# A change to a kernel

A Trainium2 kernel in raw Bass. Each change is traced through the code before it is run; then its result is given, and at the end why.

## The inputs

The reference program's inputs, by name, type and shape:

~~~text
x: float32 [64, 256, 256]
ctx_768: float32 [64, 120, 192]
L0_xattn_Wq: float32 [256, 256]
L0_xattn_Wk: float32 [192, 256]
L0_xattn_Wv: float32 [192, 256]
L0_xattn_Wo: float32 [256, 256]
L0_xattn_bo: float32 [256]
L0_ffn_ln1_g: float32 [256]
L0_ffn_ln1_b: float32 [256]
L0_ffn_w1: float32 [1024, 256]
L0_ffn_b1: float32 [1024]
L0_ffn_ln2_g: float32 [1024]
L0_ffn_ln2_b: float32 [1024]
L0_ffn_w2: float32 [256, 1024]
L0_ffn_b2: float32 [256]
~~~

## The kernel

This version passes the check below. Parts that the changes do not touch are left out, as marked.

~~~python
from contextlib import ExitStack
import numpy as np
import concourse.bass as bass
from concourse import mybir
P = 128
ALU = mybir.AluOpType
ACT = mybir.ActivationFunctionType
AX = mybir.AxisListType
F32 = mybir.dt.float32
F16 = mybir.dt.float16
BF16 = mybir.dt.bfloat16
HEADS = 8
LN_EPS = 1e-5
QMAX = 127.0
CLIP = 1e-5
MAGIC = 12582912.0
HALF_ONE = 1536.0
MAGIC_H = MAGIC + float(0x6600)
def live(b, n):
    return not isinstance(b, int) or 0 <= b < n
def after(eng, sem, count):
    if not (isinstance(count, int) and count <= 0):
        eng.wait_ge(sem, count)
def steps(eng, first, last, skew_first, skew_last, body, unroll=2, aside={}):
    skew_last -= (skew_last - skew_first) % unroll
    for i in range(first, skew_first):
        body(i, i % unroll)
        if i in aside:
            aside[i]()
    with eng.Fori(skew_first, skew_last - unroll + 1, unroll) as i:
        for n in range(unroll):
            body(i + n, n)
    for i in range(skew_last, last):
        body(i, i % unroll)
        if i in aside:
            aside[i]()
def xattn_ffn(nc, KV, x, x_t, ctx_t_in, wq, wk, wv, wo, bo, ln1_g, ln1_b, w1, b1, ln2_g, ln2_b, w2, b2, out):
    NB, ROWS, D = x.shape
    KP = ctx_t_in.shape[3]
    F = w1.shape[2]
    T = ROWS // P
    C = D // P
    FC = F // P
    HD = D // HEADS
    HC = HEADS // C
    HALF = P // 2
# ... lines 47 to 52 stand in the diff
        def sb(name, shape, dt=F32, scope=ctx):
            return scope.enter_context(nc.sbuf_tensor(name, shape, dt))
        def sem(name):
            return ctx.enter_context(nc.semaphore(name))
        banks = ctx.enter_context(nc.psum_tensor("banks", [P, 8, 512], F32))
        bank = [banks[:, n, :] for n in range(4)]
        pair_a = banks[:, 4:6, :]
        pair_b = banks[:, 6:8, :]
        ident_h = sb("ident_h", [P, P], F16)
# ... lines 62 to 72 left out
        neg_half = sb("neg_half", [P, 2 * T])
        w1_t = sb("w1_t", [P, C, F], BF16)
        w2_t = sb("w2_t", [P, FC, D], BF16)
# ... lines 76 to 85 left out
        h_dq = sb("h_dq", [P, NB, T])
# ... lines 87 to 110 left out
        w_out_done = sem("w_out_done")
# ... lines 112 to 141 left out
        on_done = sem("on_done")
        y_ps = sem("y_ps")
        xr_done = sem("xr_done")
        x1_done = sem("x1_done")
# ... lines 146 to 198 left out
        w2_sum = sb("w2_sum", [P, D], BF16)
        neg_one = sb("neg_one", [P, P], F16)
# ... lines 201 to 211 stand in the diff
        h_res2 = sb("h_res2", [P, NB, T])
        table = sb("table", [P, 1])
        gains_loaded = sem("gains_loaded")
        w2_summed = sem("w2_summed")
# ... lines 216 to 222 left out
        u_ps = sem("u_ps")
        gelu_done = sem("gelu_done")
        gnm_done = sem("gnm_done")
        ssq_done = sem("ssq_done")
        gve_done = sem("gve_done")
        gr_done = sem("gr_done")
        g_centred = sem("g_centred")
# ... lines 230 to 237 stand in the diff
        gt_done = sem("gt_done")
        y2_ps = sem("y2_ps")
        out_done = sem("out_done")
        stored = [sem(f"stored{r}") for r in range(4)]
        last_max = sem("last_max")
        last_inv = sem("last_inv")
        last_qs = sem("last_qs")
        last_quant = sem("last_quant")
        last_y = sem("last_y")
# ... lines 247 to 259 left out
        b1_cols = sb("b1_cols", [P, F // P], scope=early_mem)
        b1_part = sb("b1_part", [P, 3, F // P], BF16, scope=early_mem)
        wq_sb = sb("wq_sb", [P, C, D], scope=early_mem)
        r_diag = sb("r_diag", [P, P, T], scope=early_mem)
        early_mem.close()
        ffn_mem = ctx.enter_context(ExitStack())
# ... lines 266 to 273 stand in the diff
        k_t = sb("k_t", [P, 2, C, KP], scope=late_mem)
        v_sb = sb("v_sb", [KV, 4, D], scope=late_mem)
# ... lines 276 to 298 stand in the diff
        FFN_L0, FFN_L1, FFN_END = 8, NB - 3, NB + 3
        N_CONST = 7
# ... lines 301 to 304 left out
        with nc.Block() as block:
            @block.sync
            def _(sp):
                def load_rows():
                    for dst, src in ((g1_bc, ln1_g), (b1n_bc, ln1_b), (b2_bc, b2)):
                        sp.dma_start(dst[:, :], src.rearrange("(a n) -> a n", a=1).to_broadcast([P, D])).then_inc(rows_load, 16)
# ... lines 311 to 347 left out
                def attn(i, n):
# ... lines 349 to 368 left out
                    if live(b, NB):
                        after(sp, x1_stored[r], (b - r) * 4)
                        sp.dma_start(xr[:, r, :, :], x[b].rearrange("(t p) n -> p t n", p=P)).then_inc(xr_loaded[r], 16)
                    b, r = i - 4, n
                    if live(b, NB):
                        sp.wait_ge(b2_done, b + 1)
                        sp.dma_start(out[b].rearrange("(t p) n -> p t n", p=P), xr[:, r, :, :]).then_inc(x1_stored[r], 16)
# ... lines 376 to 380 left out
                steps(sp, A0, NB + 5, L0, L1, attn, 4, aside)
# ... lines 382 to 387 stand in the diff
                for n, b in enumerate((NB - 2, NB - 1)):
                    for t in range(T):
                        store_last(b, t, n * T + t + 1)
                sp.wait_ge(last_stored, 16 * 2 * T)
            @block.gpsimd
            def _(pool):
# ... lines 394 to 398 left out
                for m, value in ((neg_half, -0.5), (eps_t, LN_EPS), (inv_d3, 1.0 / D ** 3),
                                 (var_mul, (1.0 + LN_EPS) / D), (var_add, LN_EPS * LN_EPS)):
                    pool.memset(m[:, :], value).then_inc(s_const, 1)
                pool.memset(head_map[:, :, :, :], 0.0).then_inc(s_map, 1)
# ... lines 403 to 409 stand in the diff
                    m, part = n // 2, n % 2
                    raw = (w1_raw, w2_raw)[m][:, :, :].rearrange("p a n -> p (a n)")[:, part * C * F // 2:(part + 1) * C * F // 2]
                    return m, raw
                def round_weight(n):
# ... lines 414 to 416 left out
                    pool.tensor_scalar(raw, raw, w_inv[:, m:m + 1], MAGIC, ALU.mult, ALU.add).then_inc(w_rounded, 1)
# ... lines 418 to 458 left out
                def quantise(b, r):
                    q = r % 2
                    pool.wait_ge(h_scaled, b + 1)
                    pool.tensor_copy(h_dq[:, b, :], h_cl[:, q, :])
                    for t in range(T):
                        last = pool.tensor_scalar(h[:, r, t, :], h[:, r, t, :], h_qs[:, q, t:t + 1], MAGIC,
                                                  ALU.mult, ALU.add)
                    last.then_inc(hq_done, 1)
# ... lines 467 to 505 left out
                def store(b, r):
                    pool.wait_ge(out_done, b * T + T)
                    pool.dma_start(out[b].rearrange("(t p) n -> p t n", p=P), res[:, r, :, :],
                                   accum_op=ALU.add).then_inc(stored[r], 16)
# ... lines 510 to 540 stand in the diff
                    pool.tensor_tensor(f_r[:, m % 2, :], f_ve[:, m % 2, :], neg_half[:, 0:T], ALU.pow).then_inc(f_r_done, 1)
# ... lines 542 to 577 stand in the diff
                    pool.wait_ge(stored[r], NB * 4 if r < 2 else NB * 4 - 16)
            @block.vector
            def _(dve):
                dve.memset(ones[:, :], 1.0).then_inc(s_const, 1)
                dve.memset(neg_one[:, :], -HALF_ONE).then_inc(s_const, 1)
# ... lines 583 to 586 left out
                for c in range(C):
                    dve.scalar_tensor_tensor(out=wq_c[:, c, :], in0=bank[1][:, 0:D], scalar=-1.0 / D, in1=wq_sb[:, c, :],
                                             op0=ALU.mult, op1=ALU.add).then_inc(wq_centred, 1)
# ... lines 590 to 661 left out
                def attn(i, n):
# ... lines 663 to 704 left out
                    if live(b, NB):
# ... lines 706 to 711 left out
                        dve.tensor_tensor(q_t[:, p, :, :].rearrange("p m (t n) -> p m t n", t=T),
                                          q_p.rearrange("p m (t n) -> p m t n", t=T),
                                          r_bc[:, p, :].rearrange("p (n t) -> p t n", t=T).unsqueeze(1).to_broadcast([P, C, T, P]),
                                          ALU.mult).then_inc(q_done, 1)
# ... lines 716 to 754 stand in the diff
                    for t in range(T):
                        last = dve.bn_stats(f_st[:, p, t, :], xr[:, r, t, :])
                    last.then_inc(x1_stats, 1)
                    dve.wait_ge(x1_stats, b - NB + 3)
                    for t in range(T):
                        last = dve.bn_aggr(f_mv[:, p, t, :], f_st[:, p, t, :])
                    last.then_inc(x1_aggr, 1)
                    dve.wait_ge(x1_aggr, b - NB + 3)
                    dve.tensor_scalar(f_ve[:, p, :], f_mv[:, p, :, 1], 1.0 + LN_EPS, LN_EPS * LN_EPS,
                                      ALU.mult, ALU.add).then_inc(last_ve, 1)
# ... lines 765 to 772 left out
                def affine_h(b, r, between=None):
# ... lines 774 to 788 left out
                    dve.tensor_scalar(h_cl[:, p, :], h_max[:, p, :], CLIP, 1.0 / QMAX,
                                      ALU.max, ALU.mult).then_inc(h_clipped, 1)
                    dve.wait_ge(h_clipped, b + 1)
                    dve.reciprocal(h_qs[:, p, :], h_cl[:, p, :]).then_inc(h_scaled, 1)
# ... lines 793 to 797 left out
                statistics(NB - 2, 2)
# ... lines 799 to 837 stand in the diff
                dve.wait_ge(b2_done, NB)
                dve.wait_ge(stored[2], (NB - 4) * 4)
# ... lines 840 to 850 stand in the diff
                act.dma_start(wq_sb[:, :, :], wq.rearrange("(c p) n -> p c n", p=P)).then_inc(wq_load, 16)
# ... lines 852 to 855 left out
                def place_weight(n):
                    m, part = n // 2, n % 2
# ... lines 858 to 878 left out
                def cast_rows(b, r):
                    act.wait_ge(hq_done, b + 1)
                    after(act, turned[r], (b - r) * 4)
                    act.activation(hq[:, r, :, :], h[:, r, :, :], ACT.Copy, bias=-MAGIC).then_inc(hq_cast, 1)
# ... lines 883 to 916 left out
                def attn(i, n):
# ... lines 918 to 928 left out
                    if live(b, NB):
                        after(act, r_chain, 2 * b - 3)
                        act.wait_ge(x_loaded[p], (b - p) * 8 + 16)
                        for t in range(T):
                            act.activation(x_sq[:, p, t, :], x_in[:, p, t, :], ACT.Copy,
                                           accum_out=x_sum[:, p, t:t + 1]).then_inc(x_summed, 1)
                        for t in range(T):
                            act.wait_ge(x_summed, b * T + t + 1)
                            act.activation(x_sq[:, p, t, :], x_in[:, p, t, :], ACT.Square, scale=-float(D),
                                           bias=x_sum[:, p, t:t + 1], accum_out=x_dev[:, p, t:t + 1]).then_inc(x_ssq, 1)
                    if isinstance(i, int) and i == NB - 1:
                        bias_turned(0, 0)
                    if live(i, NB) and not (isinstance(i, int) and i == 0):
# ... lines 942 to 1008 stand in the diff
                aside[NB - 2] = copy_weight_sum
                steps(act, A0, NB, L0, L1, attn, 4, aside)
                logarithms(NB - 1)
# ... lines 1012 to 1043 stand in the diff
                def strip(j):
                    return slice(32 * j, 32 * j + 32)
                pe.wait_ge(s_const, N_CONST)
                pe.wait_ge(wq_load, 16)
                for c in range(C):
                    last = pe.matmul(bank[1][:, 0:D], ones[:, :], wq_sb[:, c, :], start=(c == 0), stop=(c == C - 1))
                last.then_inc(wq_sum, 1)
# ... lines 1051 to 1063 left out
                def sum_weights():
# ... lines 1065 to 1068 left out
                    for f in range(FC):
                        last = pe.matmul(w2s_p, ident_b[:, :], w2_t[:, f, :], start=(f == 0), stop=(f == FC - 1))
                    last.then_inc(w2s_ps, 1)
                aside = {-2: row_maps, 0: last_loads, W_STEP + 12: sum_magnitudes}
                def rows_up(b, n):
                    pe.wait_ge(bt_done, b + 2 - n % 2)
# ... lines 1075 to 1093 stand in the diff
                        for c in range(C):
                            pe.matmul(u_p[t][:, cols], h_t[:, 0, t * C + c, :], w1_t[:, c, cols],
                                      start=(c == 0), stop=False, skip_group_check=True)
                    for m in range(F // 512):
                        cols = slice(m * 512, (m + 1) * 512)
                        last = pe.matmul(u_p[t][:, cols], bias_st[32 * t:32 * t + NBIAS, 0, :],
                                         bias_mov[32 * t:32 * t + NBIAS, cols], start=False, stop=True, skip_group_check=True)
                    last.then_inc(u_ps, 1)
                def turn_bias(b):
# ... lines 1103 to 1145 stand in the diff
                    pe.wait_ge(k_done, b + 1)
                    for c in range(C):
                        for j in range(HC):
                            last = pe.matmul(sc_p[:, j, c, :], k_t[strip(j), p, c, :], q_t[strip(j), p, c, :],
                                             start=(c == 0), stop=False, skip_group_check=True)
                    last.then_inc(raw_ps, 1)
                def turn_first_minima():
                    pe.wait_ge(max_done, 1)
                    pe.transpose(nmt_first_p, nm_part[:, :, :].rearrange("p j n -> p (j n)"), ident_h[:, :]).then_inc(nmt_ps, 1)
# ... lines 1155 to 1278 left out
                steps(pe, A0, NB, L0, L1, attn, 4, aside)
                pe.wait_ge(probs_done, 4 * NB)
                sums(NB - 1, 1)
                values(NB - 1, 3)
                first_rows_up(1)
# ... lines 1284 to 1292 stand in the diff
                for r in range(4):
# ... lines 1294 to 1316 stand in the diff
def laid_out(inputs):
    a = {name: np.asarray(v) for name, v in inputs.items()}
# ... lines 1319 to 1342 left out
~~~

## The check

Each version is built for the chip and then run in the instruction-level simulator with its race detector on. The run must end, and the outputs must be finite and agree with the reference within bounds. A version can fail by a data race, a semaphore race, a deadlock, NaN or inf, wrong values, a read of memory that it has not written, or a refusal by the build. The simulator fills memory that was never written with NaN and refuses most reads of bytes that still belong to an earlier tile.

## Change 1, to the kernel above

~~~diff
--- before.py
+++ after.py
@@ -47,6 +47,7 @@
     RB = ROWS // 32
     SCALE = float(HD) ** -0.5
     NBIAS = 6
+    PART = 256
     b1_rows = nc.dram_tensor("b1_rows", [NBIAS, F], BF16, kind="Internal").ap()
     r_rows = nc.dram_tensor("r_rows", [NB, ROWS], F32, kind="Internal").ap()
     with ExitStack() as ctx:
@@ -201,11 +202,12 @@
         g_sum = sb("g_sum", [P, 2, T])
         g_nm = sb("g_nm", [P, 2, T])
         g_ssq = sb("g_ssq", [P, 2, T])
-        g_ve = sb("g_ve", [P, 2, T])
-        g_r = sb("g_r", [P, 2, T])
+        g_vm = sb("g_vm", [P, 2, 2 * T])
+        g_rq = sb("g_rq", [P, 2, 2 * T])
+        powers = sb("powers", [P, 2 * T])
         g_max = sb("g_max", [P, 4, T])
-        g_inv = sb("g_inv", [P, 2, T])
-        g_qs = sb("g_qs", [P, 2, T])
+        last_scale = sb("last_scale", [P, T])
+        last_inverse = sb("last_inverse", [P, T])
         g_dq = sb("g_dq", [P, 4, T])
         h_inv = sb("h_inv", [P, NB, T])
         h_res = sb("h_res", [P, NB, T])
@@ -230,8 +232,12 @@
         g_affine = sem("g_affine")
         g_maxed = sem("g_maxed")
         floor_set = sem("floor_set")
-        g_inverted = sem("g_inverted")
-        gqs_done = sem("gqs_done")
+        gmx_done = sem("gmx_done")
+        powers_set = sem("powers_set")
+        part_centred = sem("part_centred")
+        part_done = sem("part_done")
+        b_placed = sem("b_placed")
+        g_turned = [sem(f"g_turned{p}") for p in range(2)]
         gdq_done = sem("gdq_done")
         gq_done = sem("gq_done")
         gt_ps = sem("gt_ps")
@@ -266,8 +272,9 @@
         g2_bc = sb("g2_bc", [P, F], scope=ffn_mem)
         b2n_bc = sb("b2n_bc", [P, F], scope=ffn_mem)
         bias_st = sb("bias_st", [P, 2, P], BF16, scope=ffn_mem)
-        g = sb("g", [P, 2, T, F], scope=ffn_mem)
         gn_low = sb("gn_low", [P, 2, T, F + 4], scope=ffn_mem)
+        nq = sb("nq", [P, 2, T, F], F16, scope=ffn_mem)
+        part = sb("part", [P, 2, T, PART], scope=ffn_mem)
         late_mem = ExitStack()
         probs = sb("probs", [KV, 2, HC, C, ROWS], scope=late_mem)
         q_t = sb("q_t", [P, 2, C, ROWS], scope=late_mem)
@@ -276,23 +283,20 @@
         log_sum = sb("log_sum", [P, C, ROWS], scope=late_mem)
         inv_sum = sb("inv_sum", [P, C, ROWS], scope=late_mem)
         late_mem.close()
-        res = sb("res", [P, 4, T, D], scope=ffn_mem)
-        g_t = sb("g_t", [P, T, FC, P], F16, scope=ffn_mem)
-        g_t_last = sb("g_t_last", [P, T, FC, P], F16, scope=ffn_mem)
+        res = h
+        g_t = sb("g_t", [P, 4, T, FC, P], F16, scope=ffn_mem)
         g_dev = sb("g_dev", [P, T, F], BF16, scope=ffn_mem)
         gn_high = sb("gn_high", [P, 2, T, F + 4], scope=ffn_mem)
         gn_rows = [gn_low[:, 0, :, :], gn_low[:, 1, :, :], gn_high[:, 0, :, :], gn_high[:, 1, :, :]]
         gn = [a[:, :, 0:F] for a in gn_rows]
         gn_floor = [a[:, :, F:F + 1] for a in gn_rows]
         gn_floored = [a[:, :, 0:F + 1] for a in gn_rows]
-        gn_half = [a.bitcast(F16) for a in gn_rows]
-        gt_p = banks[:, 0:T, :].bitcast(F16).rearrange("p t (f n) -> p t f n", n=P)
-        gt_words = banks[:, 0:T, :]
-        y2_last = [bank[3][:, 0:D], pair_a[:, 0, 0:D]]
-        g_t_last_words = g_t_last[:, :, :, :].rearrange("p t f n -> p t (f n)").bitcast(F32)
-        g_t_words = g_t[:, :, :, :].rearrange("p t f n -> p t (f n)").bitcast(F32)
+        late_gt = {NB - 4: banks[:, 6:8, :], NB - 3: banks[:, 4:6, :], NB - 2: banks[:, 0:2, :], NB - 1: banks[:, 6:8, :]}
+        b2n_p = banks[:, 0:T, :].rearrange("p t n -> p (t n)")
         y2_p = bank[2].rearrange("p (t n) -> p t n", t=T)
         y2_tiles = [y2_p[:, t, :] for t in range(T)]
+        y2_other = [bank[3][:, t * D:(t + 1) * D] for t in range(T)]
+        y2_of = {NB - 4: y2_other, NB - 2: y2_other, NB - 1: [banks[:, 4, 0:D], banks[:, 5, 0:D]]}
         biast_p = bank[3][:, 512 - P:512]
         u_p = [pair_a.rearrange("p a n -> p (a n)"), pair_b.rearrange("p a n -> p (a n)")]
         A0, L0, L1 = -5, 28, NB - 5
@@ -382,6 +386,13 @@
                 for r in range(4):
                     sp.wait_ge(x1_stored[r], NB * 4)
                 sp.wait_ge(bias_load, 16 * HC)
+                def ffn(j, n):
+                    b, p = j - 2, n % 2
+                    after(sp, y2_ps, b - 3)
+                    for t in range(T):
+                        sp.wait_ge(gq_done, b * T + t + 1)
+                        sp.dma_start(g_t[:, b % 4, t, :, :], nq[:, p, t, :], transpose=True).then_inc(g_turned[p], 16)
+                steps(sp, 2, NB - 2, FFN_L0, NB - 6, ffn, 4)
                 def store_last(b, t, count):
                     sp.wait_ge(last_out, count)
                     sp.dma_start(out[b].rearrange("(t p) n -> p t n", p=P)[:, t, :], res[:, b % 4, t, :]).then_inc(last_stored, 16)
@@ -403,7 +414,10 @@
                 pool.wait_ge(s_map, 1)
                 pool.affine_select(out=head_map[:, :, :, :], in_=head_map[:, :, :, :], compare_op=ALU.not_equal, fill=1.0,
                                    base=0, pattern=[[-RB, C], [-32, HC], [-1, RB]], channel_multiplier=1).then_inc(s_map, 1)
+                pool.memset(powers[:, 0:T], -0.5).then_inc(powers_set, 1)
+                pool.memset(powers[:, T:2 * T], -1.0).then_inc(powers_set, 1)
                 pool.wait_ge(s_const, N_CONST)
+                pool.wait_ge(powers_set, 2)
                 def bias_here():
                     pool.wait_ge(s_load, 16 * 2)
                 def weight_part(n):
@@ -510,31 +524,44 @@
                 def out_scale(b, r):
                     pool.tensor_tensor(g_dq[:, r, :], g_max[:, r, :], w_out[:, 0:1].to_broadcast([P, T]),
                                        ALU.mult).then_inc(gdq_done, 1)
-                def quantise_rows(t, r):
+                def quantise_rows(t, r, scale):
                     p = r % 2
-                    pool.tensor_scalar(gn[r][:, t, :], gn[r][:, t, :], g_qs[:, p, t:t + 1], MAGIC_H,
+                    pool.tensor_scalar(nq[:, p, t, :], gn[r][:, t, :], scale, HALF_ONE,
                                        ALU.mult, ALU.add).then_inc(gq_done, 1)
+                def quantise_batch(b, r):
+                    pool.wait_ge(gr_done, b + 3)
+                    if isinstance(b, int) and b == 0:
+                        pool.wait_ge(w_out_done, 1)
+                    if isinstance(b, int) and b == NB - 2:
+                        pool.wait_ge(gt_ps, T)
+                    else:
+                        after(pool, g_turned[r % 2], 16 * (b - r % 2))
+                    out_scale(b, r)
+                    for t in range(T):
+                        quantise_rows(t, r, g_rq[:, r % 2, T + t:T + t + 1])
+                def gain_part(b, t, n):
+                    pool.wait_ge(part_centred, b * T + t + 1)
+                    pool.tensor_tensor(gn[n][:, t, F - PART:F], part[:, n % 2, t, :],
+                                       g2_bc[:, F - PART:F], ALU.mult).then_inc(part_done, 1)
+                def first_scales(b):
+                    pool.wait_ge(gve_done, b + 1)
+                    pool.tensor_tensor(g_rq[:, b % 2, 0:T], g_vm[:, b % 2, 0:T], powers[:, 0:T], ALU.pow).then_inc(gr_done, 1)
+                def scales(b, p):
+                    pool.wait_ge(g_affine, (b - 1) * T)
+                    pool.wait_ge(gve_done, b + 1)
+                    pool.wait_ge(gmx_done, b - 1)
+                    pool.tensor_tensor(g_rq[:, p, :], g_vm[:, p, :], powers[:, :], ALU.pow).then_inc(gr_done, 1)
+                def last_scales():
+                    pool.wait_ge(gmx_done, NB - 1)
+                    pool.tensor_tensor(g_rq[:, 0, T:2 * T], g_vm[:, 0, T:2 * T], powers[:, T:2 * T], ALU.pow).then_inc(gr_done, 1)
                 def ffn(j, n):
-                    p, q = n % 2, 1 - n % 2
-                    r3 = (n + 3) % 4
-                    b = j - 1
-                    if live(b, NB):
-                        if live(j, NB):
-                            pool.wait_ge(g_affine, j * T + T)
-                        pool.wait_ge(gqs_done, b + 1)
-                        if isinstance(j, int) and j == 1:
-                            pool.wait_ge(w_out_done, 1)
-                        out_scale(b, r3)
-                        for t in range(T):
-                            quantise_rows(t, r3)
-                    b = j + 1
-                    if live(b, NB):
-                        after(pool, g_affine, j * T)
-                        pool.wait_ge(gve_done, b + 1)
-                        pool.tensor_tensor(g_r[:, q, :], g_ve[:, q, :], neg_half[:, 0:T], ALU.pow).then_inc(gr_done, 1)
-                    b, r = j - 4, n
-                    if live(b, NB):
-                        store(b, r)
+                    gain_part(j, 0, n)
+                    b = j - 6
+                    if live(b, NB):
+                        store(b, (n + 2) % 4)
+                    gain_part(j, 1, n)
+                    scales(j, n % 2)
+                    quantise_batch(j - 2, (n + 2) % 4)
                 def power(b, m):
                     pool.wait_ge(h_affine, b - 1)
                     pool.wait_ge(last_ve, b - NB + 3)
@@ -542,36 +569,40 @@
                 steps(pool, A0, NB, L0, L1, attn, 4, aside)
                 scale_rows(NB - 3, 1)
                 pool.wait_ge(h_affine, NB - 2)
-                pool.wait_ge(on_done, NB)
                 add_bo(NB - 1, 3)
+                quantise(NB - 3, 1)
                 add_b2(NB - 4, 0)
+                power(NB - 2, 2)
                 pool.wait_ge(h_centred, NB - 1)
                 add_b2(NB - 3, 1)
-                ffn(-1, 3)
-                power(NB - 2, 2)
-                ffn(0, 0)
-                quantise(NB - 3, 1)
+                for t in range(T):
+                    gain_part(0, t, 0)
+                first_scales(0)
+                quantise(NB - 2, 2)
                 add_b2(NB - 2, 2)
-                ffn(1, 1)
+                for t in range(T):
+                    gain_part(1, t, 1)
+                first_scales(1)
                 power(NB - 1, 3)
-                quantise(NB - 2, 2)
                 add_b2(NB - 1, 3)
-                ffn(2, 2)
+                for t in range(T):
+                    gain_part(2, t, 2)
+                scales(2, 0)
                 quantise(NB - 1, 3)
+                quantise_batch(0, 0)
                 for r in range(4):
                     pool.wait_ge(x1_stored[r], NB * 4)
                 ffn(3, 3)
-                steps(pool, 4, NB - 1, FFN_L0, FFN_L1, ffn, 4)
-                pool.wait_ge(g_affine, NB * T)
-                pool.wait_ge(gqs_done, NB - 1)
-                out_scale(NB - 2, 2)
-                for t in range(T):
-                    quantise_rows(t, 2)
+                steps(pool, 4, NB, FFN_L0, FFN_L1, ffn, 4)
+                last_scales()
+                quantise_batch(NB - 2, 2)
+                store(NB - 6, 2)
                 pool.wait_ge(last_qs, 1)
-                quantise_rows(0, 3)
-                store(NB - 5, 3)
+                pool.wait_ge(gt_ps, 2 * T)
+                quantise_rows(0, 3, last_scale[:, 0:1])
                 pool.wait_ge(last_max, T)
                 out_scale(NB - 1, 3)
+                store(NB - 5, 3)
                 store(NB - 4, 0)
                 store(NB - 3, 1)
                 for r in range(4):
@@ -716,39 +747,37 @@
                     b = i - 1
                     if live(b, NB):
                         weigh(b, q)
-                def invert_largest(j, n):
+                def centre(j, t, n):
+                    dve.wait_ge(ssq_done, j * T + t + 1)
+                    if t == 0:
+                        after(dve, gq_done, (j - 3) * T)
+                    dve.scalar_tensor_tensor(out=gn[n][:, t, 0:F - PART], in0=u_p[t][:, 0:F - PART], scalar=g_nm[:, n % 2, t:t + 1],
+                                             in1=g2_bc[:, 0:F - PART], op0=ALU.add, op1=ALU.mult).then_inc(g_centred, 1)
+                    if isinstance(j, int) and j < 4 and t == 0:
+                        dve.memset(gn_floor[n], CLIP).then_inc(floor_set, 1)
+                def affine(j, n):
                     p = n % 2
-                    after(dve, gqs_done, j - 1)
-                    dve.wait_ge(g_maxed, j + 1)
-                    dve.reciprocal(g_inv[:, p, :], g_max[:, n, :]).then_inc(g_inverted, 1)
-                def centre(j, n):
-                    p = n % 2
-                    dve.wait_ge(gnm_done, j + 1)
-                    after(dve, gt_ps, (j - 3) * T)
-                    for t in range(T):
-                        dve.scalar_tensor_tensor(out=gn[n][:, t, :], in0=g[:, p, t, :], scalar=g_nm[:, p, t:t + 1],
-                                                 in1=g2_bc[:, :], op0=ALU.add, op1=ALU.mult).then_inc(g_centred, 1)
-                        if t == 0 and not (isinstance(j, int) and j < 5):
-                            invert_largest(j - 1, (n + 3) % 4)
-                    if isinstance(j, int) and j < 4:
-                        dve.memset(gn_floor[n], CLIP).then_inc(floor_set, 1)
-                def ffn(j, n, centred=False):
-                    p = n % 2
-                    if not centred:
-                        centre(j, n)
+                    offset = b2n_bc[:, :] if isinstance(j, int) and j < 4 else b2n_p
+                    if isinstance(j, int) and j == 4:
+                        dve.wait_ge(b_placed, 1)
                     dve.wait_ge(gr_done, j + 1)
                     for t in range(T):
+                        dve.wait_ge(part_done, j * T + t + 1)
                         dve.wait_ge(g_centred, j * T + t + 1)
-                        dve.scalar_tensor_tensor(out=gn[n][:, t, :], in0=gn[n][:, t, :], scalar=g_r[:, p, t:t + 1],
-                                                 in1=b2n_bc[:, :], op0=ALU.mult, op1=ALU.add).then_inc(g_affine, 1)
+                        dve.scalar_tensor_tensor(out=gn[n][:, t, :], in0=gn[n][:, t, :], scalar=g_rq[:, p, t:t + 1],
+                                                 in1=offset, op0=ALU.mult, op1=ALU.add).then_inc(g_affine, 1)
+                def largest_rows(j, n):
                     if isinstance(j, int) and j < 4:
                         dve.wait_ge(floor_set, j + 1)
                     after(dve, gdq_done, j - 3)
                     dve.wait_ge(g_affine, j * T + T)
                     dve.tensor_reduce(g_max[:, n, :], gn_floored[n], AX.X, ALU.max,
                                       apply_absolute_value=True).then_inc(g_maxed, 1)
-                    if isinstance(j, int) and (j < 4 or j == NB - 1):
-                        invert_largest(j, n)
+                def ffn(j, n):
+                    centre(j, 0, n)
+                    largest_rows(j - 1, (n + 3) % 4)
+                    centre(j, 1, n)
+                    affine(j, n)
                 def statistics(b, r):
                     p = r % 2
                     dve.wait_ge(x1_done, b + 1)
@@ -799,39 +828,38 @@
                 centre_h(NB - 2, 2, [f_mv[:, 0, t, 0:1] for t in range(T)])
                 weigh(NB - 1, 1)
                 dve.wait_ge(gains_loaded, 32)
-                centre(0, 0)
-                ffn(0, 0, True)
-                centre(1, 1)
+                centre(0, 0, 0)
                 affine_h(NB - 2, 2)
+                centre(0, 1, 0)
                 add_y(NB - 1, 3)
-                ffn(1, 1, True)
+                affine(0, 0)
                 statistics(NB - 1, 3)
+                centre(1, 0, 1)
                 centre_h(NB - 1, 3, [f_mv[:, 1, t, 0:1] for t in range(T)])
-                ffn(2, 2)
+                centre(1, 1, 1)
+                largest_rows(0, 0)
+                affine(1, 1)
+                centre(2, 0, 2)
                 affine_h(NB - 1, 3)
+                largest_rows(1, 1)
+                centre(2, 1, 2)
+                affine(2, 2)
                 ffn(3, 3)
                 invert_scales(2)
                 split_last()
-                steps(dve, 4, NB - 1, FFN_L0, FFN_L1, ffn, 4)
-                centre(NB - 1, 3)
-                dve.wait_ge(gr_done, NB)
-                for t in range(T):
-                    dve.wait_ge(g_centred, (NB - 1) * T + t + 1)
-                    dve.scalar_tensor_tensor(out=gn[3][:, t, :], in0=gn[3][:, t, :], scalar=g_r[:, 1, t:t + 1],
-                                             in1=b2n_bc[:, :], op0=ALU.mult, op1=ALU.add).then_inc(g_affine, 1)
+                steps(dve, 4, NB, FFN_L0, FFN_L1, ffn, 4)
                 dve.wait_ge(gdq_done, NB - 4)
-                dve.wait_ge(gqs_done, NB - 2)
-                dve.wait_ge(gq_done, (NB - 2) * T)
                 for t in range(T):
                     dve.wait_ge(g_affine, (NB - 1) * T + t + 1)
                     dve.tensor_reduce(g_max[:, 3, t:t + 1], gn_floored[3][:, t, :], AX.X, ALU.max,
                                       apply_absolute_value=True).then_inc(last_max, 1)
                     dve.wait_ge(last_max, t + 1)
-                    dve.reciprocal(g_inv[:, 1, t:t + 1], g_max[:, 3, t:t + 1]).then_inc(last_inv, 1)
+                    dve.reciprocal(last_inverse[:, t:t + 1], g_max[:, 3, t:t + 1]).then_inc(last_inv, 1)
                     dve.wait_ge(last_inv, t + 1)
-                    dve.tensor_scalar(g_qs[:, 1, t:t + 1], g_inv[:, 1, t:t + 1], QMAX, None, ALU.mult).then_inc(last_qs, 1)
+                    dve.tensor_scalar(last_scale[:, t:t + 1], last_inverse[:, t:t + 1], QMAX, None, ALU.mult).then_inc(last_qs, 1)
                 dve.wait_ge(last_qs, T)
-                dve.tensor_scalar(gn[3][:, 1, :], gn[3][:, 1, :], g_qs[:, 1, 1:2], MAGIC_H, ALU.mult, ALU.add).then_inc(last_quant, 1)
+                dve.wait_ge(gt_ps, 2 * T)
+                dve.tensor_scalar(nq[:, 1, 1, :], gn[3][:, 1, :], last_scale[:, 1:2], HALF_ONE, ALU.mult, ALU.add).then_inc(last_quant, 1)
                 def add_residual(b, t, r, y):
                     dve.scalar_tensor_tensor(out=res[:, r, t, :], in0=y[t], scalar=g_dq[:, r, t:t + 1],
                                              in1=xr[:, r, t, :], op0=ALU.mult, op1=ALU.add).then_inc(last_out, 1)
@@ -840,11 +868,11 @@
                 dve.wait_ge(y2_ps, NB - 1)
                 dve.wait_ge(gdq_done, NB)
                 for t in range(T):
-                    add_residual(NB - 2, t, 2, y2_tiles)
+                    add_residual(NB - 2, t, 2, y2_of[NB - 2])
                 dve.wait_ge(stored[3], (NB - 4) * 4)
                 for t in range(T):
                     dve.wait_ge(last_y, t + 1)
-                    add_residual(NB - 1, t, 3, y2_last)
+                    add_residual(NB - 1, t, 3, y2_of[NB - 1])
             @block.scalar
             def _(act):
                 act.preload_act_table_set("natural_log_exp_and_others")
@@ -942,67 +970,59 @@
                         exponentials(i, p, range(HC))
                     if live(i - 2, NB):
                         row_statistics(i - 2, p, (n + 2) % 4)
+                def gelu(b, t, p):
+                    act.wait_ge(u_ps, b * T + t + 1)
+                    act.activation(u_p[t], u_p[t], ACT.Gelu, scale=h_dq[:, b, t:t + 1],
+                                   accum_out=g_sum[:, p, t:t + 1]).then_inc(gelu_done, 1)
                 def deviation(b, t, p):
                     act.wait_ge(gelu_done, b * T + t + 1)
-                    act.activation(g_dev[:, t, :], g[:, p, t, :], ACT.Square, scale=-float(F),
+                    act.activation(g_nm[:, p, t:t + 1], g_sum[:, p, t:t + 1], ACT.Copy, scale=-1.0 / F).then_inc(gnm_done, 1)
+                    after(act, part_done, (b - 2) * T + t + 1)
+                    act.wait_ge(gnm_done, b * T + t + 1)
+                    act.activation(part[:, p, t, :], u_p[t][:, F - PART:F], ACT.Identity,
+                                   bias=g_nm[:, p, t:t + 1]).then_inc(part_centred, 1)
+                    act.activation(g_dev[:, t, :], u_p[t], ACT.Square, scale=-float(F),
                                    bias=g_sum[:, p, t:t + 1], accum_out=g_ssq[:, p, t:t + 1]).then_inc(ssq_done, 1)
-                def gelu(b, t, p):
-                    act.wait_ge(u_ps, b * T + t + 1)
-                    act.activation(g[:, p, t, :], u_p[t], ACT.Gelu, scale=h_dq[:, b, t:t + 1],
-                                   accum_out=g_sum[:, p, t:t + 1]).then_inc(gelu_done, 1)
-                def mean(b, p):
-                    act.wait_ge(gelu_done, b * T + T)
-                    act.activation(g_nm[:, p, :], g_sum[:, p, :], ACT.Copy, scale=-1.0 / F).then_inc(gnm_done, 1)
-                def deviations(b, p):
-                    deviation(b, 0, p)
-                    mean(b, p)
-                    second_deviation(b, p)
-                def second_deviation(b, p):
-                    deviation(b, 1, p)
+                def variance(b, p):
                     after(act, gr_done, b - 1)
                     act.wait_ge(ssq_done, b * T + T)
-                    act.activation(g_ve[:, p, :], g_ssq[:, p, :], ACT.Copy, scale=1.0 / F ** 3, bias=LN_EPS).then_inc(gve_done, 1)
+                    act.activation(g_vm[:, p, 0:T], g_ssq[:, p, :], ACT.Copy, scale=1.0 / F ** 3, bias=LN_EPS).then_inc(gve_done, 1)
+                def step_size(b, r):
+                    after(act, gr_done, b + 1)
+                    act.wait_ge(g_maxed, b + 1)
+                    act.activation(g_vm[:, r % 2, T:2 * T], g_max[:, r, :], ACT.Copy, scale=1.0 / QMAX).then_inc(gmx_done, 1)
                 def bias_turned(b, p):
                     act.wait_ge(bt_ps, b + 2)
                     after(act, u_ps, (b - 2) * T)
                     act.activation(bias_st[:, p, :], biast_p, ACT.Copy).then_inc(bt_done, 2)
-                def quant_scale(b, r):
-                    p = r % 2
-                    after(act, gq_done, (b - 1) * T)
-                    act.wait_ge(g_inverted, b + 1)
-                    act.activation(g_qs[:, p, :], g_inv[:, p, :], ACT.Copy, scale=QMAX).then_inc(gqs_done, 1)
                 def gelus_turned(b):
                     for t in range(T):
-                        act.wait_ge(gt_ps, b * T + t + 1)
-                        after(act, y2_ps, b)
-                        act.activation(g_t_words[:, t, :], gt_words[:, t, :], ACT.Copy).then_inc(gt_done, 1)
+                        act.wait_ge(gt_ps, (b - NB + 4) * T + t + 1)
+                        act.activation(g_t[:, b % 4, t, :, :].rearrange("p f n -> p (f n)").bitcast(F32),
+                                       late_gt[b][:, t, :], ACT.Copy).then_inc(gt_done, 1)
                 def residual(b, t, r):
+                    y = y2_of[b][t] if isinstance(b, int) and b in y2_of else y2_p[:, t, :]
                     act.wait_ge(y2_ps, b + 1)
                     act.wait_ge(gdq_done, b + 1)
                     if t == 0:
                         after(act, stored[r], (b - r) * 4)
-                    act.activation(res[:, r, t, :], y2_p[:, t, :], ACT.Copy, scale=g_dq[:, r, t:t + 1]).then_inc(out_done, 1)
+                    act.activation(res[:, r, t, :], y, ACT.Copy, scale=g_dq[:, r, t:t + 1]).then_inc(out_done, 1)
                 def ffn(j, n):
-                    q = 1 - n % 2
-                    b = j + 1
-                    if live(b, NB):
-                        after(act, g_centred, j * T)
-                        for t in range(T):
-                            gelu(b, t, q)
-                        deviations(b, q)
-                    b = j - 1
-                    if live(b, NB):
-                        quant_scale(b, (n + 3) % 4)
-                    b = j - 3
-                    if live(b, NB):
-                        for t in range(T):
-                            residual(b, t, (n + 1) % 4)
+                    p = n % 2
+                    for t in range(T):
+                        gelu(j, t, p)
+                        deviation(j, t, p)
+                    variance(j, p)
+                    b = j - 2
+                    if live(b, NB):
+                        step_size(b, (n + 2) % 4)
                     b = j + 3
                     if n % 2 == 1 and live(b, NB):
                         bias_turned(b, n // 2)
-                    b = j - 2
-                    if live(b, NB):
-                        gelus_turned(b)
+                    b = j - 5
+                    if live(b, NB):
+                        for t in range(T):
+                            residual(b, t, (n + 3) % 4)
                 def copy_weight_sum():
                     act.wait_ge(w2s_ps, 1)
                     act.activation(w2_sum[:, :], w2s_p, ACT.Copy).then_inc(w2_summed, 1)
@@ -1012,32 +1032,30 @@
                 inverses(NB - 1)
                 act.activation(table[:, :], ones[:, 0:1], ACT.Gelu)
                 act.wait_ge(x1_ssq, (NB - 2) * T)
-                gelu(0, 0, 0)
-                gelu(0, 1, 0)
-                deviations(0, 0)
+                ffn(0, 0)
                 bias_turned(2, 1)
                 cast_rows(NB - 4, 0)
-                for t in range(T):
-                    gelu(1, t, 1)
-                deviations(1, 1)
-                act.wait_ge(g_centred, T)
-                for t in range(T):
-                    gelu(2, t, 0)
-                deviations(2, 0)
                 cast_rows(NB - 3, 1)
-                quant_scale(0, 0)
-                bias_turned(4, 0)
+                ffn(1, 1)
+                cast_rows(NB - 2, 2)
                 ffn(2, 2)
-                cast_rows(NB - 2, 2)
                 ffn(3, 3)
                 cast_rows(NB - 1, 3)
+                act.wait_ge(x1_done, NB)
+                act.wait_ge(on_done, NB)
+                act.activation(b2n_p, b2n_bc[:, :], ACT.Copy).then_inc(b_placed, 1)
                 steps(act, 4, NB, FFN_L0, FFN_L1, ffn, 4)
+                gelus_turned(NB - 4)
+                step_size(NB - 2, 2)
+                for t in range(T):
+                    residual(NB - 5, t, 3)
+                gelus_turned(NB - 3)
+                for t in range(T):
+                    residual(NB - 4, t, 0)
+                gelus_turned(NB - 2)
                 for t in range(T):
                     residual(NB - 3, t, 1)
-                gelus_turned(NB - 2)
-                for t in range(T):
-                    act.wait_ge(gt_ps, (NB - 1) * T + t + 1)
-                    act.activation(g_t_last_words[:, t, :], gt_words[:, t, :], ACT.Copy).then_inc(gt_done, 1)
+                gelus_turned(NB - 1)
             @block.tensor
             def _(pe):
                 low, high = slice(0, HALF), slice(HALF, P)
@@ -1075,19 +1093,19 @@
                     if isinstance(b, int) and b < 6:
                         pe.wait_ge(turned[n], 16 * (b // 4) + 16)
                     for t in range(T):
-                        after(pe, gelu_done, (b - 1) * T + t + 1)
+                        pe.wait_ge(g_centred, (b - 1) * T + t + 1)
+                        pe.wait_ge(ssq_done, (b - 1) * T + t + 1)
                         for m in range(F // 512):
                             cols = slice(m * 512, (m + 1) * 512)
                             for c in range(C):
                                 pe.matmul(u_p[t][:, cols], h_t[:, b, t * C + c, :], w1_t[:, c, cols],
                                           start=(c == 0), stop=False, skip_group_check=True)
-                    for m in range(F // 512):
-                        for t in range(T):
-                            k = 32 * (T * (n % 2) + t)
+                        k = 32 * (T * (n % 2) + t)
+                        for m in range(F // 512):
                             cols = slice(m * 512, (m + 1) * 512)
                             last = pe.matmul(u_p[t][:, cols], bias_st[k:k + NBIAS, n // 2, :],
                                              bias_mov[k:k + NBIAS, cols], start=False, stop=True, skip_group_check=True)
-                    last.then_inc(u_ps, T)
+                        last.then_inc(u_ps, 1)
                 def first_rows_up(t):
                     for m in range(F // 512):
                         cols = slice(m * 512, (m + 1) * 512)
@@ -1103,43 +1121,36 @@
                     after(pe, bt_done, b)
                     pe.matmul(biast_p, bias_row[:, bass.ds(b, 2), :, :].rearrange("p b t n -> p (b t n)"), ident_b[:, :],
                               start=True, stop=True).then_inc(bt_ps, 2)
-                def turn_gelus(b, t, r):
-                    after(pe, gt_done, (b - 1) * T + t + 1)
+                def turn_gelus(b, t):
                     for f in range(FC):
-                        last = pe.transpose(gt_p[:, t, f, :], gn_half[r][:, t, 2 * f * P:2 * (f + 1) * P:2], ident_h[:, :])
+                        last = pe.transpose(late_gt[b][:, t, :].bitcast(F16).rearrange("p (f n) -> p f n", n=P)[:, f, :],
+                                            nq[:, b % 2, t, f * P:(f + 1) * P], ident_h[:, :])
                     last.then_inc(gt_ps, 1)
-                def rows_down(b, t, y, turned_rows, first):
-                    pe.wait_ge(gt_done, b * T + t + 1)
+                def rows_down(b, t, y, r, first):
                     for f in range(FC):
-                        pe.matmul(y[t], turned_rows[:, t, f, :], w2_t[:, f, :],
+                        pe.matmul(y[t], g_t[:, r, t, f, :], w2_t[:, f, :],
                                   start=(first and f == 0), stop=False, skip_group_check=True)
+                def correct(y):
+                    pe.matmul(y, neg_one[:, :], w2_sum[:, :].unsqueeze(1).to_broadcast([P, T, D]),
+                              start=False, stop=True, skip_group_check=True).then_inc(y2_ps, 1)
+                def batch_down(b, r):
+                    after(pe, out_done, b * T)
+                    if isinstance(b, int) and b == 0:
+                        pe.wait_ge(w2_summed, 1)
+                    pe.wait_ge(g_turned[r % 2], 16 * (b - r % 2) + 32)
+                    for t in range(T):
+                        rows_down(b, t, y2_tiles, r, t == 0)
+                    correct(y2_p)
                 def ffn(j, n):
-                    r2 = (n + 2) % 4
                     b = j + 3
                     if n % 2 == 1 and live(b, NB):
                         turn_bias(b)
-                    b = j - 2
-                    if live(b, NB):
-                        if isinstance(b, int) and b == 0:
-                            pe.wait_ge(x1_done, NB)
-                        for t in range(T):
-                            pe.wait_ge(gq_done, b * T + t + 1)
-                            if isinstance(b, int) and b == 0 and t == 1:
-                                pe.wait_ge(on_done, NB)
-                            turn_gelus(b, t, r2)
-                    b = j + 2
-                    if live(b, NB):
-                        rows_up(b, r2)
-                    b = j - 2
-                    if live(b, NB):
-                        after(pe, out_done, b * T)
-                        if isinstance(b, int) and b == 0:
-                            pe.wait_ge(x1_done, NB)
-                            pe.wait_ge(w2_summed, 1)
-                        for t in range(T):
-                            rows_down(b, t, y2_tiles, g_t, t == 0)
-                        pe.matmul(y2_p, neg_one[:, :], w2_sum[:, :].unsqueeze(1).to_broadcast([P, T, D]),
-                                  start=False, stop=True, skip_group_check=True).then_inc(y2_ps, 1)
+                    b = j + 1
+                    if live(b, NB):
+                        rows_up(b, (n + 1) % 4)
+                    b = j - 4
+                    if live(b, NB):
+                        batch_down(b, n)
                 def scores(b, p):
                     after(pe, probs_done, 4 * b)
                     pe.wait_ge(q_done, b + 1)
@@ -1284,9 +1295,8 @@
                 project(NB - 2, 0)
                 pe.wait_ge(split_chain, 10)
                 turn_bias(2)
-                rows_up(1, 1)
                 project(NB - 1, 1)
-                rows_up(2, 2)
+                ffn(0, 0)
                 ffn(1, 1)
                 ffn(2, 2)
                 ffn(3, 3)
@@ -1294,23 +1304,39 @@
                     pe.wait_ge(turned[r], NB * 4)
                 pe.wait_ge(last_split, 5)
                 steps(pe, 4, NB, FFN_L0, FFN_L1, ffn, 4)
-                pe.wait_ge(gq_done, (NB - 2) * T + 1)
-                turn_gelus(NB - 2, 0, 2)
-                pe.wait_ge(out_done, (NB - 2) * T)
-                rows_down(NB - 2, 0, y2_tiles, g_t, True)
-                pe.wait_ge(gq_done, (NB - 2) * T + 2)
-                turn_gelus(NB - 2, 1, 2)
-                pe.wait_ge(gq_done, (NB - 1) * T + 1)
-                turn_gelus(NB - 1, 0, 3)
-                rows_down(NB - 2, 1, y2_tiles, g_t, False)
-                pe.matmul(y2_p, neg_one[:, :], w2_sum[:, :].unsqueeze(1).to_broadcast([P, T, D]),
-                          start=False, stop=True, skip_group_check=True).then_inc(y2_ps, 1)
-                rows_down(NB - 1, 0, y2_last, g_t_last, True)
-                pe.matmul(y2_last[0], neg_one[:, :], w2_sum[:, :], start=False, stop=True, skip_group_check=True).then_inc(last_y, 1)
+                def turn_late(b, t):
+                    pe.wait_ge(gq_done, b * T + t + 1)
+                    turn_gelus(b, t)
+                def late_down(b, t, y, first):
+                    pe.wait_ge(gt_done, (b - NB + 4) * T + t + 1)
+                    rows_down(b, t, y, b % 4, first)
+                pe.wait_ge(g_centred, NB * T)
+                pe.wait_ge(ssq_done, NB * T)
+                for t in range(T):
+                    turn_late(NB - 4, t)
+                turn_late(NB - 3, 0)
+                for t in range(T):
+                    late_down(NB - 4, t, y2_other, t == 0)
+                correct(bank[3].rearrange("p (t n) -> p t n", t=T))
+                turn_late(NB - 3, 1)
+                pe.wait_ge(out_done, (NB - 4) * T)
+                for t in range(T):
+                    late_down(NB - 3, t, y2_tiles, t == 0)
+                correct(y2_p)
+                pe.wait_ge(g_affine, NB * T)
+                for t in range(T):
+                    turn_late(NB - 2, t)
+                pe.wait_ge(out_done, (NB - 3) * T)
+                late_down(NB - 2, 0, y2_other, True)
+                turn_late(NB - 1, 0)
+                late_down(NB - 2, 1, y2_other, False)
+                correct(bank[3].rearrange("p (t n) -> p t n", t=T))
+                late_down(NB - 1, 0, y2_of[NB - 1], True)
+                pe.matmul(y2_of[NB - 1][0], neg_one[:, :], w2_sum[:, :], start=False, stop=True, skip_group_check=True).then_inc(last_y, 1)
                 pe.wait_ge(last_quant, 1)
-                turn_gelus(NB - 1, 1, 3)
-                rows_down(NB - 1, 1, y2_last, g_t_last, True)
-                pe.matmul(y2_last[1], neg_one[:, :], w2_sum[:, :], start=False, stop=True, skip_group_check=True).then_inc(last_y, 1)
+                turn_gelus(NB - 1, 1)
+                late_down(NB - 1, 1, y2_of[NB - 1], True)
+                pe.matmul(y2_of[NB - 1][1], neg_one[:, :], w2_sum[:, :], start=False, stop=True, skip_group_check=True).then_inc(last_y, 1)
 INS = ["x", "x_t", "ctx_t", "L0_xattn_Wq", "L0_xattn_Wk", "L0_xattn_Wv", "L0_xattn_Wo", "L0_xattn_bo",
        "L0_ffn_ln1_g", "L0_ffn_ln1_b", "w1_t", "L0_ffn_b1", "L0_ffn_ln2_g", "L0_ffn_ln2_b",
        "w2_t", "L0_ffn_b2"]
~~~

### Trace

1. Hunks in order.
- PART = 256.
- g_ve, g_r, g_inv, g_qs become g_vm, g_rq (both [P,2,2T]), powers, last_scale, last_inverse.
- New semaphores gmx_done, powers_set, part_centred, part_done, b_placed, g_turned[2].
- Memory: g goes; nq (F16) and part come; res becomes h; g_t grows to four slots; late_gt, b2n_p (banks 0-1), y2_other (bank 3).
- SP gains DMA transposes nq to g_t.
- Pool: powers memsets, quantise to nq, gain_part, joint pow in scales, new prologue and tail.
- DVE: centre reads u_p in PSUM, affine takes its offset from b2n_p, maxima lag one batch, new prologue.
- ACT: Gelu in place in PSUM, part, step_size, late copies.
- PE: rows_up per t, batch_down four steps late, new tail.

2. Sizes. bank[2] split as (t n) with T = 2 and two 512-column banks per u_p give D = 256, F = 1024, FC = 8. Old g is 16 KiB; nq 8 KiB plus part 4 KiB is 12 KiB. Old res, g_t, g_t_last are 8+4+4 = 16 KiB; new g_t is 4·2·8·128·2 B = 16 KiB, so g_dev and gn_high keep their offsets within the late overlay. The late tensors move 4 KiB down over the closed early area, whose contents are partly left out; no overlap can be shown.

3. res = h. Can residual overwrite h before it is used? residual(0) comes at ACT j=5, after `cast_rows(NB - 1, 3)` on the same queue. It also waits y2_ps 1, and PE passed `pe.wait_ge(turned[r], NB * 4)` before batch_down(0), which proves the casts complete. Closed.

4. SP transposes. b = j-2 runs 0..NB-5, two DMAs of 16 each. Parity p after batch b holds 16*(b-p)+32, which batch_down waits for. Could batch b+2 fill batch b's count? Its DMAs need gq_done, and Pool's quantise_batch(b+2) first waits `16 * (b - r % 2)` with its own b, the full total through the previous batch of that parity. No mixing. Slot b%4 is reused after y2_ps >= b-3, batch b-4 consumed. Source is F16, two bytes, issued from SP, destination SBUF, as the Trainium skill's DMA page asks of a transpose. The queue that turns hq is left out.

5. Values. nq = x·scale + 1536 in F16, where spacing is 1, gives 1536+q; correct() subtracts 1536·w2_sum. The scale is (max/127)^-1 and the floor column CLIP remains. This agrees with the earlier low-half trick (0x6600).

6. g_vm and g_rq. scales(j) writes rstd of j and the scale of j-2 in slot j%2. It waits g_affine (j-1)*T, so rstd of j-2 was consumed; gmx_done j-1 means step_size(j-2) is done; gve_done j+1. quantise_batch(j-2) waits gr_done j+1. At the end: NB joint or first scales plus last_scales give NB+1, which quantise_batch(NB-2) needs. Consistent.

7. PSUM. Gelu rewrites u_p[t]; DVE centre waits ssq_done, after every ACT read; PE rows_up waits both g_centred and ssq_done per t. t=0 uses banks 4-5, t=1 banks 6-7, so engines working on different t do not share a bank. DVE takes one PSUM tensor in centre (u_p) and one in affine (b2n_p), within the PSUM page's limit. b2n_p is placed after x1_done NB and on_done NB, the waits the earlier gt_p used on banks 0 and 1; affine j>=4 follows b_placed.

8. Prologue deadlock. PE ffn(0) rows_up(1) needs g_centred 1 and 2; DVE centre(0,1) follows affine_h(NB-2), needing power(NB-2,2), which Pool issues before gain_part(0). gain_part(1) needs ACT ffn(1), whose u_ps comes from that rows_up. quantise_batch(0) waits w_out_done before Pool ffn(3). Is w_out_done set in invert_scales(2), after DVE ffn(3)? The old Pool ffn(1) waited for it before supplying gr_done 3 to DVE ffn(2), so a producer there would have hung the passing version. Closed.

9. Middle trip j=20. DVE centre needs gq_done 34, from Pool ffn(18). Affine needs gr_done 21; that needs gmx_done 19 from ACT step_size(18), which needs g_maxed 19 from DVE ffn(19). PE batch_down(16) needs out_done 32, from residual(15) in ACT ffn(20), which needs rows_up(20) from PE j=19. No cycle. Pool store(14) uses slot (20+2)%4 = 2 = 14%4.

10. Tail. gt_ps: NB-4 gives 1,2; NB-3 gives 3,4; NB-2 5,6; NB-1 7,8. Pool waits T before nq[0] is rewritten, 2T before nq[1]; DVE also waits 2T. late_gt[NB-1] reuses banks 6-7 after gt_done 2 was met by PE; banks 4-5 become y2 after gt_done 4; banks 0-1 after g_affine NB*T. Bank 3 is reused after out_done (NB-3)*T. stored totals: NB*4 for r<2, NB*4-16 otherwise. All agree.

11. New reads of the gain rows. Pool's gain_part reads `g2_bc[:, F - PART:F]`. The only wait printed on those loads is `dve.wait_ge(gains_loaded, 32)`, just before DVE centre(0,0,0). Does anything carry that to Pool before gain_part(0, t, 0)? Its own wait is part_centred t+1, from ACT deviation(0,t). That follows gelu(0,t), waiting u_ps 1 or 2, which first_rows_up supplies; its printed part has no wait on the new centring. ACT's printed earlier waits, x1_ssq among them, belong to attention.

12. Pool's other route to DVE: `pool.wait_ge(h_centred, NB - 1)` is met by centre_h(NB-2, 2), and power(NB-2) by statistics(NB-2). Both stand before the gains wait in DVE's order. quantise(NB-3) needs h_scaled NB-2, earlier still. quantise(NB-2), whose h_scaled NB-1 does come after the gains wait, is placed after gain_part(0) and first_scales(0). So no printed edge joins the g2_bc load to gain_part(0).

13. From gain_part(1) on an edge exists: part_centred 3 needs u_ps 3, rows_up(1) waits g_centred 1, and DVE centred after the gains wait. ACT's read of b2n_bc for b_placed has that path too. The fault is confined to batch 0. The DMA page says only the full completion count shows the data landed. The gains DMAs and much of Pool's attention code are left out; a wait there on gains_loaded would close the gap, but the old Pool read neither gain row and needed none.

14. Forecast. Counts, slots and banks hold in steady state and tail. The first fault is gain_part(0), a Pool read of g2_bc that no printed wait orders after the DMA writing it: a data race whatever the timing. Residual doubt is the unseen Pool and load lines.

Verdict before the run: it fails with a data race (chance of passing: 30 in 100).

### Result

The version failed with a data race.

~~~text
RaceCondition: Single-core race (core 0)
WRITE(g_dq) without proper synchronization with prior op READ(g_dq) which is Activation instruction #1891, but this WRITE is only synchronized with Activation instructions through #1890.
Prior Instruction I-6413 : ACT Activation wait:S[stored3]>=224 out=[dt.float32@h_set+1536:[[2048, 128], [1, 256]]] in=[dt.float32@banks_set+1024:[[4096, 128], [1, 256]], 0, dt.float32@g_dq_set+6:[[8, 128], [1, 1]], 0] func=ActivationFunctionType.Copy  update:S[out_done]++1
Current Instruction I-2479 :  PL TensorTensor wait:S[last_max]>=2 out=[dt.float32@g_dq_set+6:[[8, 128], [1, 2]]] in=[dt.float32@g_max_set+6:[[8, 128], [1, 2]], dt.float32@w_out_set:[[1, 128], [0, 2]]] op=AluOpType.mult  update:S[gdq_done]++1
~~~

## Trying a fix

Pool writes g_dq slot 3 in `out_scale(NB - 1, 3)` while ACT `residual(NB - 5, 0, 3)` may still read it. Offset 6 is slot 3; stored3>=224 equals (b-3)*4, so b=59=NB-5 with NB=64. The write itself waits last_max 2. Pool's latest printed proof about ACT is gmx_done NB-1 in `last_scales()`: step_size(NB-2), directly before that residual, hence likely #1890. Only `store(NB - 5, 3)` waits out_done (NB-4)*T, and the change moved it behind out_scale. The repair can put that wait first; restoring the store there needs no new wait. For slot 2, residual(NB-6) precedes step_size(NB-2) on ACT, so `quantise_batch(NB - 2, 2)` is covered. In ffn, store(j-6) precedes quantise_batch(j-2). No other printed place needs mending.

~~~diff
--- before.py
+++ after.py
@@ -601,7 +601,7 @@
                 pool.wait_ge(gt_ps, 2 * T)
                 quantise_rows(0, 3, last_scale[:, 0:1])
+                store(NB - 5, 3)
                 pool.wait_ge(last_max, T)
                 out_scale(NB - 1, 3)
-                store(NB - 5, 3)
                 store(NB - 4, 0)
                 store(NB - 3, 1)
~~~

out_done (NB-4)*T proves both residuals of NB-5 complete before slot 3 is rewritten. Their inputs need batch_down(NB-5), late turns of NB-4 and step_size(NB-2), none of which waits for gdq_done NB, so no cycle is seen. quantise_rows(0,3) stays before the store, so PE is still fed. Counts and space are unchanged. The remaining risk is a later race or wrong values in the tail, which the first fault would have hidden. Chance of passing: 86 in 100.

The patched version passed the check.

The run confirms the cause: the pair is gone and no later fault appeared. The patched version was not run on a chip. The patch cures the fault by restoring the former order; its price is that the last `out_scale` now also follows the issue of that store. The first try's "Only `store(NB - 5, 3)` waits out_done (NB-4)*T" holds for Pool alone: PE has `pe.wait_ge(out_done, (NB - 4) * T)`, after the turns that Pool's `gt_ps` wait counts.

## Why change 1 failed

The deciding rule, from the Trainium skill's architecture page, is that engines run in parallel and are ordered only by semaphores. A rewrite of a rotating slot therefore needs a wait that covers its last reader on another engine. Before the change, `store(NB - 5, 3)` stood ahead of `out_scale(NB - 1, 3)` and supplied it.

On a chip the scale could be overwritten before ACT used it, giving wrong rows of batch `NB - 5`; not run.

The trace in hindsight. The race was forecast from a wrong cause. Steps 11 to 14 blamed `gain_part(0)` reading `g2_bc`. The patched version leaves that code unchanged and draws no race, so no fault was reported there; an order presumably stands in left-out lines, on which step 13 admitted it depended.

Step 14 is false in "Counts, slots and banks hold in steady state and tail", since slot 3 of `g_dq` does not hold in the tail. It is false too in "The first fault is gain_part(0)". Step 13 is false in "The fault is confined to batch 0": the reported pair is a read for batch `NB - 5` and a write for batch `NB - 1`. Step 10 counted the tail's `gt_ps`, banks and `stored` totals but left out `g_dq`; its numbers recount correctly.

To carry over. When the tail of a pipelined kernel is reordered, find for each rewrite of a rotating slot the wait that covers the slot's last reader on another engine, including a wait hidden in a helper such as `store`, and check that it still precedes the write.
